# A change to a kernel

A Trainium2 kernel in raw Bass. Each change is traced through the code before it is run; then its result is given, and at the end why.

## The inputs

From the reference program:

~~~python
kernel_name = 'mk_early_fusion_embed_d1_tok_img512_r4_f5a298'
~~~

The reference program's inputs, by name, type and shape:

~~~text
x: float32 [64, 3, 224, 224]
x_txt: int32 [64, 128]
L0_tok_W: float32 [128, 2352]
L0_tok_b: float32 [128]
L0_tok_class_token: float32 [1, 128]
L0_tok_pos_embed: float32 [65, 128]
L0_txt_W: float32 [128, 5]
L0_txt_b: float32 [128]
L0_attn_w_qkv: float32 [384, 128]
L0_attn_w_proj: float32 [128, 128]
L0_attn_b_proj: float32 [128]
L0_ffn_gate_Wk: float32 [128, 128]
L0_ffn_gate_bk: float32 [128]
L0_ffn_expert_queries: float32 [8, 128]
L0_ffn_Wqkv: float32 [8, 384, 128]
L0_ffn_bqkv: float32 [8, 384]
L0_ffn_Wo: float32 [8, 128, 128]
L0_ffn_bo: float32 [8, 128]
L0_ffn_g1: float32 [8, 128]
L0_ffn_be1: float32 [8, 128]
L0_ffn_W1: float32 [8, 512, 128]
L0_ffn_bf1: float32 [8, 512]
L0_ffn_W2: float32 [8, 128, 512]
L0_ffn_bf2: float32 [8, 128]
L0_ffn_g2: float32 [8, 128]
L0_ffn_be2: float32 [8, 128]
~~~

## The kernel

This version passes the check below. Parts that the changes do not touch are left out, as marked.

~~~python
from contextlib import ExitStack
import concourse.bass as bass
from concourse import mybir
F32 = mybir.dt.float32
F16 = mybir.dt.float16
BF16 = mybir.dt.bfloat16
I32 = mybir.dt.int32
ALU = mybir.AluOpType
ACT = mybir.ActivationFunctionType
AX = mybir.AxisListType.X
B = 64
D = 128
# ... lines 13 to 16 left out
SEQT = 128
# ... lines 18 to 21 left out
SEGS = 64
# ... lines 23 to 26 left out
UB = 8
NU = B // UB
UC = UB * NT
HC = UC // 2
# ... lines 31 to 33 left out
E = 8
F = 512
FCH = F // D
KP = 112
KJ = 3 * 28 * 28 // KP
SCALE = DH ** -0.5
# ... lines 40 to 45 stand in the diff
              bp=1, tokb=1, cls=1, txtb=1, gbk=1)
EATT = dict(wq=D, wk=D, wv=D, bq=1, bk=1, bv=1)
EFFN = dict(wo=D, w1=F, w2=F, pick=D, bo=1, g1=1, be1=1, bf1=FCH, bf2=1, g2=1)
def columns(block):
    at, out = 0, {}
    for name, n in block.items():
# ... lines 52 to 58 left out
def build(nc, x_in, xt_in, xr_in, const_in, shared_in, tokw_in, eatt_in, effn_in, out):
    with ExitStack() as ctx:
        def sb(name, shape, dt=F32):
            return ctx.enter_context(nc.sbuf_tensor(name, shape, dt))
        def sem(name):
            return ctx.enter_context(nc.semaphore(name))
# ... lines 65 to 90 left out
        sqf = sb("sqf", [128, UC])
        rs = sb("rs", [128, UC])
        rsf = sb("rsf", [128, UC])
        qf = sb("qf", [128, UC])
        kf = sb("kf", [128, UC])
        qh = sb("qh", [128, 2, UC], F16)
        ql = sb("ql", [128, 2, UC], F16)
        kh = sb("kh", [128, 2, UC], F16)
        kl = sb("kl", [128, 2, UC], F16)
# ... lines 100 to 118 left out
        pick16 = sb("pick16", [NPART * E, D], BF16)
# ... lines 120 to 122 left out
        x1 = sb("x1", [128, UC])
        g = sb("g", [128, 2, UC])
        acc = sb("acc", [128, UC])
# ... lines 126 to 133 left out
        gate_t16 = sb("gate_t16", [NPART * E, UC], BF16)
        htok = sb("htok", [NT, UB, D])
        outtext = sb("outtext", [SEQT, UB, D])
        pA = ctx.enter_context(nc.psum_tensor("pA", [128, 2, 512], F32))
        pB = ctx.enter_context(nc.psum_tensor("pB", [128, 2, 512], F32))
# ... lines 139 to 142 left out
        pAu, pBu = pA[:, :, 0:HC], pB[:, :, 0:HC]
# ... lines 144 to 153 left out
        s_effn = [sem(f"s_effn{i}") for i in range(2)]
# ... lines 155 to 172 left out
        f_w1 = [[sem(f"f_w1_{i}_{k}") for k in range(2)] for i in range(FCH)]
        f_ge = [[sem(f"f_ge_{i}_{k}") for k in range(2)] for i in range(FCH)]
        f_l1, f_l2, n1_l, n2_l = (sem(n) for n in ("f_l1", "f_l2", "n1_l", "n2_l"))
        f_w2p = [sem(f"f_w2p_{i}") for i in range(FCH)]
# ... lines 177 to 186 left out
        def ea(par, name, a=0, b=None):
            lo, hi = ACOL[name]
            return eatt[par][:, lo + a:(hi if b is None else lo + b)]
        def ef(par, name, a=0, b=None, p=128):
            lo, hi = FCOL[name]
            return effn[par][0:p, lo + a:(hi if b is None else lo + b)]
        def halves(t):
            return t.rearrange("p (k c) -> p k c", k=2)
        block = ctx.enter_context(nc.Block())
        @block.sync
        def _(sp):
            sp.dma_start(const[:, :], const_in).then_inc(s_const, 16)
            sp.dma_start(tokw[:, :, :], tokw_in).then_inc(s_tokw, 16)
            for hf in range(2):
                sp.dma_start(patches[:, hf], x_in[0, hf]).then_inc(s_patch[hf], 16)
            sp.dma_start(shared[:, :], shared_in).then_inc(s_shared, 16)
            sp.dma_start(text_i[:, :], xt_in).then_inc(s_text, 16)
            def unit(u, last):
# ... lines 205 to 207 left out
                def load_att(e):
                    sp.wait_ge(a_kf, u * 8 + max(e - 1, 0))
# ... lines 210 to 213 left out
                for e in range(E):
                    sp.wait_ge(f_acc, u * 8 + max(e - 1, 0))
                    sp.dma_start(effn[e % 2][:, :], effn_in[e]).then_inc(s_effn[e % 2], 16)
                    if e + 2 < E:
                        load_att(e + 2)
                    if e == 1 and not last:
                        for hf in range(2):
                            sp.wait_ge((e_mm0, e_mm1)[hf], u + 1)
                            sp.dma_start(patches[:, hf], x_in[bass.ds(u + 1, 1), hf].rearrange("a p k c -> (a p) k c")).then_inc(s_patch[hf], 16)
# ... lines 223 to 226 left out
            with sp.Fori(0, NU - 1) as u:
# ... lines 228 to 231 left out
        def _(pe):
            mm = nc.tensor.matmul
            def over_halves(psum, lhsT, rhs, start=True, stop=True):
                for k in range(2):
                    last = mm(psum[:, k, 0:HC], lhsT, halves(rhs)[:, k], start=start, stop=stop)
                return last
            def weigh_values(N, b, par):
                img = b % UB
                pe.wait_ge(pt_main, N + b + 1 + CREDIT)
                pe.wait_ge(pt_rest, N + b + 1 + CREDIT)
                pe.wait_ge(ctx_ready, N + b + CREDIT)
                for h in range(H):
                    s = 32 * (h // 2)
                    v = vtok[par][:, img * H // 2 + h // 2, 32 * (h % 2):32 * (h % 2) + 32]
                    last = mm(pP[s:s + 32, 1, 0:NT], v, probs_t[:, b % 2, h * NT:(h + 1) * NT],
                              start=(h % 2 == 0), stop=(h % 2 == 1), tile_position=(0, s))
                last.then_inc(ctx_done, 1)
            def transpose_probs(N, b):
                pe.wait_ge(norm_ready, N + b + 1 + CREDIT)
                pe.wait_ge(pt_main, N + b + CREDIT)
                pe.wait_ge(pt_rest, N + b + CREDIT)
                pe.wait_ge(ctx_ready, N + b - 1 + CREDIT)
                for j in reversed(range(RT)):
                    o = pP[0:NT, 0, j * RP:(j + 1) * RP] if j < PTL else pP[0:NT, 1, PR0:PR0 + RP]
                    last = nc.tensor.transpose(o, probs[0:RP, b % 4, j, 0:NT], cc("I", RP, 0, RP))
                last.then_inc(pt_done, 1)
            def scores(N, b, par):
                pe.wait_ge(qx_ready, N + b + 1 + CREDIT)
                pe.wait_ge(qxl_ready, N + b + 1 + CREDIT)
                pe.wait_ge(max_ready, N + b - 1 + CREDIT)
                mm(pS[:, b % 2, 0:RT * NT], ones16[0:3, :], lnn[:, b:b + 1, :].broadcast_to((3, RT, NT)), start=True, stop=False,
                   skip_group_check=True)
                for j in range(RT):
                    o = pS[:, b % 2, j * NT:(j + 1) * NT]
                    rows = slice(j * RP, j * RP + 128)
                    cols = slice(b * NT, (b + 1) * NT)
                    mm(o, qxh[:, b % 2, rows], kh[:, par, cols], start=False, stop=False, skip_group_check=True)
                    mm(o, qxh[:, b % 2, rows], kl[:, par, cols], start=False, stop=False, skip_group_check=True)
                    last = mm(o, qxl[:, b % 2, rows], kh[:, par, cols], start=False, stop=True, skip_group_check=True)
                last.then_inc(scores_done, 1)
            def project_qk(par):
                over_halves(pA, ea(par, "wq"), xn[:, :]).then_inc(a_q, 1)
                over_halves(pB, ea(par, "wk"), xn[:, :]).then_inc(a_k, 1)
            def project_v(par):
                for b in range(UB):
# ... lines 277 to 297 stand in the diff
                            mm(pA[:, 0, HC + D:HC + D + 1], cc("C"), ef(1 - par, "bo"), start=True, stop=True).then_inc(f_cw, 1)
# ... lines 299 to 323 stand in the diff
                                if c >= 1:
                                    pe.wait_ge(f_ge[c - 1][hf], G)
                                if c < FCH:
                                    mm(pA[:, hf, 0:HC], ef(1 - par, "w1", c * D, (c + 1) * D), halves(x1[:, :])[:, hf],
                                       start=True, stop=True).then_inc(f_w1[c][hf], 1)
                                if c >= 1:
                                    last = mm(pB[:, hf, 0:HC], ef(1 - par, "w2", (c - 1) * D, c * D), halves(g[:, (c - 1) % 2, :])[:, hf],
# ... lines 331 to 346 stand in the diff
            pe.wait_ge(s_init, 1)
            with pe.Fori(0, NU) as u:
                for hf in range(2):
                    pe.wait_ge(s_patch[hf], (u + 1) * 16)
                    if hf == 0:
                        pe.wait_ge(f_t, u * 8)
                        pe.wait_ge(o_te, u)
                    for j in range(KJ):
                        last = mm(pA[:, hf, 0:4 * NP], tokw[:, j, :], patches[:, hf, j, :], start=(j == 0), stop=(j == KJ - 1))
                    last.then_inc((e_mm0, e_mm1)[hf], 1)
                pe.wait_ge(u_oh, u + 1)
                pe.wait_ge(o_xe, u)
                pe.wait_ge(f_rg, u * 8)
                for k in range(2):
                    last = mm(pB[0:SEGS, k, 0:4 * NTP], segof[:, :], onehot[:, 4 * k:4 * k + 4, :].rearrange("p b t -> p (b t)"),
# ... lines 362 to 369 left out
                over_halves(pB, cc("C"), hA[:, :, :].rearrange("p b t -> p (b t)")).then_inc(n1_c, 1)
                pe.wait_ge(n1_sq, u + 1)
                over_halves(pA, cc("J"), sq[:, :]).then_inc(n1_v, 1)
                pe.wait_ge(n1_x, u + 1)
                over_halves(pA, sc("wq"), xn[:, :]).then_inc(l_q, 1)
                over_halves(pB, sc("wk"), xn[:, :]).then_inc(l_k, 1)
                pe.wait_ge(l_qe, u + 1)
                for b in range(UB):
                    last = mm(pA[0:NT, b // 4, (b % 4) * D:(b % 4 + 1) * D], xn[:, b * NT:(b + 1) * NT], sc("wk"), start=True, stop=True)
# ... lines 379 to 381 left out
                for b in range(UB):
                    last = mm(pA[0:NT, b // 4, (b % 4) * D:(b % 4 + 1) * D], xn[:, b * NT:(b + 1) * NT], sc("wv"), start=True, stop=True)
                last.then_inc(l_v, 1)
                pe.wait_ge(u_cnt4, u + 1)
                for b in range(UB):
                    last = mm(pB[:, 0, b * SEGS:(b + 1) * SEGS], ktok[:, b * D:(b + 1) * D], count4[0:NT, b, :], start=True, stop=True)
# ... lines 388 to 391 left out
                NB = pe.snap(u * 72)
                LB = pe.snap(u * 8)
                for i in range(NSTEP):
                    b = i - 1
                    if 0 <= b < UB:
# ... lines 397 to 399 left out
                        pt = pB[0:SEGS, 0, 0:RT * RP // 2].bitcast(BF16)
# ... lines 401 to 404 left out
                    if 0 <= b < UB:
                        pe.wait_ge(l_selc, LB + b + 1)
                        pe.wait_ge(rden_ready, NB + b + CREDIT)
                        for j in range(RT):
                            last = mm(pB[:, 1, j * NTP:(j + 1) * NTP], chosen_t[:, j * RP:j * RP + 128], count_t[:, b, :], start=True, stop=True)
                        last.then_inc(l_w, 1)
                    b = i - 3
                    if 0 <= b < UB:
                        weigh_values(NB, b, 1)
# ... lines 414 to 417 left out
                    if b < UB:
# ... lines 419 to 423 left out
                        mm(pA[:, b % 2, 0:RT * RW], ones16[0:1, :], sentinel[:, :, :].rearrange("p j w -> p (j w)"),
                           start=True, stop=False, skip_group_check=True)
                        for j in range(RT):
                            rows = slice(j * RP, j * RP + 128)
                            mm(pA[:, b % 2, j * RW:(j + 1) * RW], qxf[:, b % 2, rows], klm[:, b, NTP:NTP + RW],
# ... lines 429 to 432 left out
                over_halves(pA, sc("wp"), cx[:, 1, :, :].rearrange("p b t -> p (b t)")).then_inc(l_pr, 1)
                pe.wait_ge(l_hb, u + 1)
                over_halves(pB, cc("C"), hB[:, :]).then_inc(n2_c, 1)
                pe.wait_ge(n2_sq, u + 1)
                over_halves(pA, cc("J"), sq[:, :]).then_inc(n2_v, 1)
                pe.wait_ge(n2_x, u + 1)
                over_halves(pA, sc("gwk"), xn[:, :]).then_inc(g_key, 1)
                pe.wait_ge(g_keye, u + 1)
                for j in range(RT):
                    last = mm(pS[0:RP, 0, j * E:(j + 1) * E], qf[:, j * RP:(j + 1) * RP], sc("eq"), start=True, stop=True)
# ... lines 443 to 447 left out
                last.then_inc(g_gt, 1)
                pe.wait_ge(g_gte, 2 * u + 2)
                over_halves(pA, sc("be2", NPART * E), gate_t[:, :]).then_inc(g_b2, 1)
                pe.wait_ge(g_acc, u + 1)
                pe.wait_ge(s_eatt[0], u * 64 + 16)
# ... lines 453 to 464 stand in the diff
                for b in range(UB):
                    last = nc.tensor.transpose(pA[0:NT, b // 4, (b % 4) * D:(b % 4 + 1) * D], acc[:, b * NT:(b + 1) * NT], cc("I"))
                last.then_inc(o_t, 1)
                pe.wait_ge(o_te, u + 1)
                pe.wait_ge(u_oht, u + 1)
                for b in range(UB):
                    last = mm(pB[:, b // 4, (b % 4) * D:(b % 4 + 1) * D], onehot_t[:, b, :], htok[:, b, :], start=True, stop=True)
                last.then_inc(o_x, 1)
        @block.scalar
        def _(act):
            def A(out_, in_, f, **kw):
                return nc.scalar.activation(out_, in_, f, **kw)
            def evac_probs(N, b):
                act.wait_ge(pt_done, N + b + 1 + CREDIT)
                act.wait_ge(ctx_done, N + b - 1 + CREDIT)
                A(probs_t[:, b % 2, 0:PTL * RP], pP[0:NT, 0, 0:PTL * RP], ACT.Copy).then_inc(pt_main, 1)
                A(probs_t[:, b % 2, PTL * RP:RT * RP], pP[0:NT, 1, PR0:PR0 + RP], ACT.Copy).then_inc(pt_rest, 1)
            def evac_ctx(N, b, par, bias=True, last=False):
                act.wait_ge(ctx_done, N + b + 1 + CREDIT)
                if not last:
                    act.wait_ge(pt_done, N + b + 2 + CREDIT)
                kw = dict(bias=bvc[:, par:par + 1]) if bias else {}
                A(cx[:, par, b % UB, :], pP[:, 1, 0:NT], ACT.Identity, **kw).then_inc(ctx_ready, 1)
            def exps(N, b):
                act.wait_ge(max_ready, N + b + 1 + CREDIT)
                p = probs[0:RP, b % 4, :, 0:NT]
                A(p, p, ACT.Exp).then_inc(exp_done, 1)
            def project_q(G, par):
                act.wait_ge(a_q, G + 1)
                A(halves(qf[:, :]), pAu, ACT.Identity, bias=ea(par, "bq"), scale=1.0).then_inc(a_qf, 1)
            def project_k(G, par):
                act.wait_ge(a_kf, G + 1)
                A(kh[:, par, :], kf[:, :], ACT.Copy).then_inc(a_kh, 1)
            def spread(par):
                return vtok[par][:, :, :].rearrange("p q (a d) -> p q a d", a=4)[:, :, 0:4:3, :]
            def project_v(N, G, par):
                act.wait_ge(ctx_ready, N + CREDIT)
                A(bvc[:, par:par + 1], ea(par, "bv"), ACT.Copy).then_inc(a_bv, 1)
                act.wait_ge(a_bv, G + 1)
                act.wait_ge(a_v, G + 1)
                A(spread(par), pA[0:NT, :, :].rearrange("p k (q a d) -> p (k q) a d", a=2, d=DH), ACT.Copy).then_inc(a_ve, 1)
            def rstd(psum, buf, v, l, r, n):
                act.wait_ge(v, n)
# ... lines 508 to 554 stand in the diff
            act.wait_ge(s_const, 16)
            act.wait_ge(s_init, 1)
            act.preload_act_table_set(LN_EXP)
            with act.Fori(0, NU) as u:
                act.wait_ge(u_ln, u + 1)
                A(lnw[:, 2, :], lnw[:, 1, :], ACT.Ln).then_inc(u_lne, 1)
                act.wait_ge(n1_c, u + 1)
                A(halves(sq[:, :]), pBu, ACT.Square).then_inc(n1_sq, 1)
                rstd(pAu, rs, n1_v, n1_l, n1_r, u + 1)
                act.wait_ge(l_kt, u + 1)
                A(ktok[:, :].rearrange("p (k c) -> p k c", k=2), pA[0:NT, :, :], ACT.Copy).then_inc(l_kte, 1)
                act.wait_ge(l_v, u + 1)
                A(spread(1), pA[0:NT, :, :].rearrange("p k (q a d) -> p (k q) a d", a=2, d=DH), ACT.Copy).then_inc(l_ve, 1)
                act.wait_ge(l_kc, u + 1)
                A(klm[:, :, NTP:NTP + SEGS], pB[:, 0, :].rearrange("p (b m) -> p b m", b=UB), ACT.Copy).then_inc(l_kce, 1)
                NB = act.snap(u * 72)
                LB = act.snap(u * 8)
                for i in range(NSTEP):
                    b = i - 1
                    if 0 <= b < UB:
                        act.wait_ge(l_selt, LB + b + 1)
                        act.wait_ge(l_w, LB + b)
                        A(chosen_t[:, 0:RT * RP], pB[0:SEGS, 0, 0:RT * RP // 2].bitcast(BF16), ACT.Copy).then_inc(l_selc, 1)
                    if 0 <= i - 2 < UB:
                        evac_probs(NB, i - 2)
                    if 0 <= i - 3 < UB:
                        evac_ctx(NB, i - 3, 1, bias=False, last=(i - 3 == UB - 1))
                    b = i - 1
                    if 0 <= b < UB:
                        act.wait_ge(l_sm, LB + b + 1)
                        A(probs[0:RP, b % 4, :, :], probs[0:RP, b % 4, :, :], ACT.Exp).then_inc(exp_done, 1)
                act.wait_ge(n2_c, u + 1)
                A(halves(sq[:, :]), pBu, ACT.Square).then_inc(n2_sq, 1)
                rstd(pAu, rs, n2_v, n2_l, n2_r, u + 1)
                act.wait_ge(g_max, u + 1)
                A(gate[:, 1], gate[:, 0], ACT.Exp, scale=float(D) ** -0.5).then_inc(g_exp, 1)
                act.wait_ge(s_eatt[0], u * 64 + 16)
                G = act.snap(u * 8)
                project_q(G, 0)
# ... lines 594 to 604 stand in the diff
                act.wait_ge(s_out, u * 32)
                A(htok[:, :, :].rearrange("p (k b) d -> p k (b d)", k=2), pA[0:NT, :, :], ACT.Copy).then_inc(o_te, 1)
        @block.gpsimd
        def _(pool):
            pool.sem_inc(norm_ready, CREDIT)
            pool.sem_inc(qxl_ready, CREDIT)
            pool.wait_ge(s_init, 1)
            def norm(N, b, w):
                pool.wait_ge(rden_ready, N + b + 1 + CREDIT)
                p = probs[0:RP, b % 4, :, 0:w]
                nc.gpsimd.tensor_tensor(p, p, rden[0:RP, b % 4, :, None].broadcast_to((RP, RT, w)), ALU.mult).then_inc(norm_ready, 1)
            def mask_low(N, b, par):
                pool.wait_ge(scores_done, N + b - 1 + CREDIT)
# ... lines 618 to 623 stand in the diff
                        mask_low(N, i + 1, par)
                    elif next_weights is not None:
                        pool.wait_ge(a_ql, G + 2)
# ... lines 627 to 643 stand in the diff
        def _(dve):
            V = nc.vector
            for s in (qx_ready, scores_done, neg_ready, den_ready, max_ready, rden_ready, pt_done, ctx_done):
                dve.sem_inc(s, CREDIT)
            def bc(ap, dim, n):
                shape = list(ap.shape)
# ... lines 650 to 655 left out
            for ins in (
                lambda: V.tensor_copy(segof[:, :], cc("A")),
                lambda: V.tensor_copy(ident16[:, :], cc("I")),
                lambda: V.tensor_scalar(mask16[:, :, :].rearrange("p h t -> p (h t)"), cc("mask"), SCALE, None, ALU.mult),
                lambda: V.tensor_scalar(maskf[:, :, :].rearrange("p h t -> p (h t)"), cc("mask"), SCALE, None, ALU.mult),
# ... lines 661 to 674 left out
                lambda: V.tensor_scalar(hA[:, :, 0:1], bc(sc("pos", 128, 0, 1)[:, None, :], 1, UB), sc("cls"), None, ALU.mult),
                lambda: V.tensor_scalar(hA[:, :, T0:NT], bc(sc("txtw")[:, None, :], 1, UB), sc("txtb"), None, ALU.add),
# ... lines 677 to 681 left out
            def mask_high(N, b, par):
                dve.wait_ge(scores_done, N + b - 1 + CREDIT)
                c = b % UB * NT
                V.tensor_tensor(qxh[:, b % 2, 0:H * NT].rearrange("p (h t) -> p h t", h=H), mask16[:, :, :],
                                bc(qh[:, par, c:c + NT][:, None, :], 1, H), ALU.mult).then_inc(qx_ready, 1)
            def less_max(N, b):
# ... lines 688 to 692 left out
                V.tensor_tensor(probs[0:RP, b % 4, :, 0:NT], scores_b, bc(negmax[0:RP, b % 2, :, None], 2, NT), ALU.add)\
                    .then_inc(max_ready, 1)
            def denominators(N, b):
                dve.wait_ge(exp_done, N + b + 1 + CREDIT)
                V.tensor_reduce(den[0:RP, b % 4, :], probs[0:RP, b % 4, :, 0:NT], AX, ALU.add).then_inc(den_ready, 1)
                dve.wait_ge(den_ready, N + b + 1 + CREDIT)
                dve.wait_ge(norm_ready, N + b - 2 + CREDIT)
                V.reciprocal(rden[0:RP, b % 4, :], den[0:RP, b % 4, :]).then_inc(rden_ready, 1)
# ... lines 701 to 761 stand in the diff
                CH = dve.snap(u * NUCH)
                links = [0]
                def link(ins, own=False):
                    links[0] += 1
                    ins.then_inc(u_chain, 1)
# ... lines 767 to 778 left out
                for k in range(2):
                    last = V.tensor_tensor(count_t[:, 4 * k:4 * k + 4, :], pB[0:SEGS, k, 0:4 * NTP].rearrange("p (b t) -> p b t", b=4),
                                           bc(cc("MT", SEGS)[:, None, :], 1, 4), ALU.add)
                last.then_inc(u_cnt_t, 1)
                dve.wait_ge(u_n0, u + 1)
                V.scalar_tensor_tensor(count4[:, :, :], pS[0:NTP, 0, :].rearrange("p (b m) -> p b m", b=UB), 1.0 / SEGL,
                                       bc(cc("M4", NTP)[:, None, :], 1, UB), ALU.mult, ALU.add).then_inc(u_cnt4, 1)
                link(V.tensor_copy(lnw[:, 0, :], pS[0:3, 1, 0:UB * NCLS]))
                V.tensor_scalar(lnw[:, 1, :], lnw[:, 0, :], 1.0, None, ALU.max).then_inc(u_ln, 1)
                link(V.tensor_scalar(lnw[:, 3, :], lnw[:, 0, :], 0.5, -1e30, ALU.is_lt, ALU.mult))
                dve.wait_ge(u_lne, u + 1)
                link(V.tensor_tensor(lnw[:, 4, :], lnw[:, 2, :], lnw[:, 3, :], ALU.add))
                link(V.tensor_copy(lnpart[:, 0, :], lnw[:, 4, :]))
                link(V.tensor_tensor(lnw[:, 5, :], lnw[:, 4, :], lnpart[:, 0, :], ALU.subtract))
                link(V.tensor_copy(lnpart[:, 1, :], lnw[:, 5, :]))
                link(V.tensor_tensor(lnpart[:, 2, :], lnw[:, 5, :], lnpart[:, 1, :], ALU.subtract))
                link(V.tensor_scalar(lnw[:, 6, :], lnpart[:, 0, :], cc("I", 3, 0, 1), None, ALU.mult))
                link(V.scalar_tensor_tensor(lnw[:, 7, :], lnpart[:, 1, :], cc("I", 3, 1, 2), lnw[:, 6, :], ALU.mult, ALU.add))
                V.scalar_tensor_tensor(lnn[:, :, T0:NT], lnpart[:, 2, :].rearrange("p (b c) -> p b c", b=UB), cc("I", 3, 2, 3),
                                       lnw[:, 7, :].rearrange("p (b c) -> p b c", b=UB), ALU.mult, ALU.add).then_inc(u_lnn, 1)
                for hf in range(2):
                    dve.wait_ge((e_mm0, e_mm1)[hf], u + 1)
                    V.scalar_tensor_tensor(hA[:, 4 * hf:4 * hf + 4, 1:T0], pA[:, hf, 0:4 * NP].rearrange("p (b t) -> p b t", b=4),
                                           sc("tokb"), bc(sc("pos", 128, 1, 1 + NP)[:, None, :], 1, 4), ALU.add, ALU.mult)\
                        .then_inc(e_ev, 1)
                dve.wait_ge(n1_r, u + 1)
                V.tensor_tensor(halves(xn[:, :]), pBu, halves(rs[:, :]), ALU.mult).then_inc(n1_x, 1)
                dve.wait_ge(l_q, u + 1)
                V.tensor_copy(halves(qf[:, :]), pAu).then_inc(l_qe, 1)
                dve.wait_ge(l_k, u + 1)
                for k in range(2):
                    last = V.tensor_copy(klm[:, 4 * k:4 * k + 4, 0:NT], pB[:, k, 0:HC].rearrange("p (b t) -> p b t", b=4))
                last.then_inc(l_ke, 1)
                dve.wait_ge(l_qe, u + 1)
                NB = dve.snap(u * 72)
                LB = dve.snap(u * 8)
                TB = dve.snap(u * (8 * NLINK))
                def mask_f(b):
                    dve.wait_ge(scores_done, NB + b - 1 + CREDIT)
                    V.tensor_tensor(qxf[:, b % 2, 0:H * NT].rearrange("p (h t) -> p h t", h=H),
                                    maskf[:, :, :],
                                    bc(qf[:, None, b * NT:(b + 1) * NT], 1, H), ALU.mult).then_inc(qx_ready, 1)
# ... lines 821 to 828 left out
                def choose(b):
                    dve.wait_ge(scores_done, NB + b + 1 + CREDIT)
                    dve.sem_inc(passed_dve, 1)
                    for j in range(RT):
                        last = V.max(top8[0:RP, j, :], pA[0:RP, b % 2, j * RW:(j + 1) * RW])
                    tlink(last, own=True)
                    for j in range(RT):
                        last = V.match_replace(routed[0:RP, j, :], top8[0:RP, j, :], pA[0:RP, b % 2, j * RW:(j + 1) * RW], -3e38)
# ... lines 837 to 839 left out
                def key_counts(b):
                    return pB[0:RP, 1, 0:RT * NTP].rearrange("p (j t) -> p j t", j=RT)
                def scores_of_chosen(b):
                    dve.wait_ge(l_w, LB + b + 1)
                    s = pS[0:RP, b % 2, 0:RT * NTP].rearrange("p (j t) -> p j t", j=RT)
                    tlink(V.tensor_scalar(pen[0:RP, :, :], key_counts(b), 0.0, -1e30, ALU.is_equal, ALU.mult))
                    tlink(V.tensor_tensor(pen[0:RP, :, :], pen[0:RP, :, :], s, ALU.add))
# ... lines 847 to 849 left out
                    V.tensor_tensor(probs[0:RP, b % 4, :, :], pen[0:RP, :, :], bc(negmax[0:RP, b % 2, :, None], 2, NTP), ALU.add)\
                        .then_inc(l_sm, 1)
                def weigh(b):
                    p = probs[0:RP, b % 4, :, :]
                    dve.wait_ge(exp_done, NB + b + 1 + CREDIT)
                    V.tensor_tensor(p, p, key_counts(b), ALU.mult).then_inc(max_ready, 1)
                    dve.wait_ge(max_ready, NB + b + 1 + CREDIT)
                    V.tensor_reduce(den[0:RP, b % 4, :], p, AX, ALU.add).then_inc(den_ready, 1)
# ... lines 858 to 869 left out
                V.scalar_tensor_tensor(halves(hB[:, :]), pAu, sc("bp"), halves(hA[:, :, :].rearrange("p b t -> p (b t)")), ALU.add, ALU.add)\
                    .then_inc(l_hb, 1)
                dve.wait_ge(n2_r, u + 1)
                V.tensor_tensor(halves(xn[:, :]), pBu, halves(rs[:, :]), ALU.mult).then_inc(n2_x, 1)
                dve.wait_ge(g_key, u + 1)
                V.tensor_scalar(halves(qf[:, :]), pAu, sc("gbk"), None, ALU.add).then_inc(g_keye, 1)
# ... lines 876 to 878 left out
                V.tensor_tensor(gate[:, 0], s, bc(gate_s[:, 0, :, None], 2, E), ALU.add).then_inc(g_max, 1)
                dve.wait_ge(g_exp, u + 1)
                link(V.tensor_reduce(gate_s[:, 1, :], gate[:, 1], AX, ALU.add))
                link(V.reciprocal(gate_s[:, 2, :], gate_s[:, 1, :]))
                link(V.tensor_tensor(gall[:, :, 6:6 + E], gate[:, 1], bc(gate_s[:, 2, :, None], 2, E), ALU.mult), own=True)
# ... lines 884 to 892 left out
                V.scalar_tensor_tensor(gate[:, 2], gout[:, :, 6:6 + E], 0.0, gall[:, :, 6:6 + E], ALU.is_lt, ALU.mult).then_inc(g_msk, 1)
                dve.wait_ge(g_msk, u + 1)
                link(V.tensor_reduce(gate_s[:, 3, :], gate[:, 2], AX, ALU.add))
                link(V.tensor_scalar(gate_s[:, 4, :], gate_s[:, 3, :], 1e-9, None, ALU.add))
                V.reciprocal(gate_s[:, 5, :], gate_s[:, 4, :]).then_inc(g_rec, 1)
                dve.wait_ge(g_rec, u + 1)
                V.tensor_tensor(gate[:, 5], gate[:, 2], bc(gate_s[:, 5, :, None], 2, E), ALU.mult).then_inc(g_gated, 1)
                dve.wait_ge(g_gated, u + 1)
                link(V.tensor_copy(gpart[:, 0], gate[:, 5]))
                link(V.tensor_tensor(gate[:, 3], gate[:, 5], gpart[:, 0], ALU.subtract))
                link(V.tensor_copy(gpart[:, 1], gate[:, 3]))
                link(V.tensor_tensor(gpart[:, 2], gate[:, 3], gpart[:, 1], ALU.subtract))
# ... lines 905 to 909 left out
                dve.wait_ge(g_gte, 2 * u + 1)
                V.tensor_copy(gate_t16[:, :], gate_t[:, :]).then_inc(g_gte, 1)
                dve.wait_ge(g_b2, u + 1)
                V.tensor_tensor(halves(acc[:, :]), pAu, halves(hB[:, :]), ALU.add).then_inc(g_acc, 1)
                dve.wait_ge(s_eatt[0], u * 64 + 16)
# ... lines 915 to 928 stand in the diff
                dve.wait_ge(s_out, u * 32)
                V.tensor_copy(outtext[:, :, :].rearrange("p (k b) d -> p k (b d)", k=2), pB[:, :, :]).then_inc(o_xe, 1)
def kernel(**inputs):
    import numpy as np
    import concourse.bacc as bacc
# ... lines 934 to 945 left out
    A = np.zeros((SEQT, SEGS), f32)
    A[pos_of, seg_of] = 1
# ... lines 948 to 955 left out
    const = put(CCOL, CW, dict(
        C=np.eye(128, dtype=f32) - f32(1 / 128), J=np.full((128, 128), 1 / 128, f32), I=np.eye(128, dtype=f32),
        mask=np.repeat(mask, NT, axis=1), A=A, tcol=np.tile(tval, (128, 1)), M4=M / SEGL, MT=M.T, tval=tval[:, None]))
# ... lines 959 to 966 left out
    for e in range(E):
# ... lines 968 to 971 left out
        effn.append(put(FCOL, FW, dict(
            wo=a["L0_ffn_Wo"][e], w1=a["L0_ffn_W1"][e].T,
            w2=a["L0_ffn_W2"][e].T.reshape(FCH, D, D).transpose(1, 0, 2), pick=pick,
            bo=a["L0_ffn_bo"][e][:, None], g1=a["L0_ffn_g1"][e][:, None], be1=a["L0_ffn_be1"][e][:, None],
            bf1=a["L0_ffn_bf1"][e].reshape(FCH, D).T, bf2=a["L0_ffn_bf2"][e][:, None], g2=a["L0_ffn_g2"][e][:, None])))
# ... lines 977 to 986 left out
~~~

## The check

Each version is built for the chip and then run in the instruction-level simulator with its race detector on. The run must end, and the outputs must be finite and agree with the reference within bounds. A version can fail by a data race, a semaphore race, a deadlock, NaN or inf, wrong values, a read of memory that it has not written, or a refusal by the build. The simulator fills memory that was never written with NaN and refuses most reads of bytes that still belong to an earlier tile.

## Change 1, to the kernel above

~~~diff
--- before.py
+++ after.py
@@ -40,6 +40,7 @@
 LN_EXP = "natural_log_exp_and_others"
 EPS = 1e-5
 NSTEP = UB + 3
+WITHIN = {6: 1}
 NPART = 3
 CONST = dict(C=D, J=D, I=D, mask=H * NT, A=SEGS, tcol=NTP, M4=SEGS, MT=NTP, tval=1)
 SHARED = dict(wq=D, wk=D, wv=D, wp=D, gwk=D, eq=E, be2=D, pos=1 + NP, txtw=NCLS,
@@ -277,21 +278,30 @@
                     last = mm(pA[0:NT, b // 4, (b % 4) * D:(b % 4 + 1) * D], xn[:, b * NT:(b + 1) * NT], ea(par, "wv"),
                               start=True, stop=True)
                 last.then_inc(a_v, 1)
-            def body(N, G, par, next_weights, ffn_weights, att=True):
+            def gate_rows(G):
+                pe.wait_ge(f_l2, G)
+                pe.wait_ge(f_pick, G)
+                over_halves(pB, pick16[:, :], gate_t16[:, :]).then_inc(f_g, 1)
+            def body(N, G, par, next_weights, ffn_weights, att=True, closing=True):
+                ffn = ffn_weights is not None
+                def attend(i):
+                    if att:
+                        scores(N, i, par)
+                    if (-3 if ffn else 0) <= i - 3 < (UB if att else 0):
+                        weigh_values(N, i - 3, par if i >= 3 else 1 - par)
+                    if (-2 if ffn else 0) <= i - 2 < (UB if att else 0):
+                        transpose_probs(N, i - 2)
                 if att:
                     pe.wait_ge(a_kl, G + 1)
                     pe.wait_ge(a_kh, G + 1)
                     pe.wait_ge(a_ve, G + 1)
-                first = 0 if ffn_weights is None else -3
                 for i in range(UB):
-                    if att:
-                        scores(N, i, par)
-                    if first <= i - 3 < (UB if att else 0):
-                        weigh_values(N, i - 3, par if i >= 3 else 1 - par)
-                    if first <= i - 2 < (UB if att else 0):
-                        transpose_probs(N, i - 2)
-                    if i == 0:
-                        if ffn_weights is not None:
+                    if not (ffn and i in WITHIN):
+                        attend(i)
+                    if i == 0 and closing:
+                        gate_rows(G - 1)
+                    if i == 1:
+                        if ffn:
                             pe.wait_ge(s_effn[1 - par], ffn_weights)
                             pe.wait_ge(f_t, G - 1)
                             mm(pA[:, 0, HC:HC + D], ef(1 - par, "wo"), cc("C"), start=True, stop=True)
@@ -299,25 +309,25 @@
                         if next_weights is not None:
                             pe.wait_ge(s_eatt[1 - par], next_weights)
                             project_qk(1 - par)
-                    if i == 1 and next_weights is not None:
+                    if i == 2 and next_weights is not None:
                         pe.wait_ge(a_qf, G + 2)
-                        if ffn_weights is not None:
+                        if ffn:
                             pe.wait_ge(f_cwe, G)
                         project_v(1 - par)
-                    if ffn_weights is None:
+                    if not ffn:
                         continue
-                    if i == 2:
+                    if i == 3:
                         pe.wait_ge(ctx_ready, N + CREDIT)
                         pe.wait_ge(f_cwe, G)
                         if next_weights is not None:
                             pe.wait_ge(a_kf, G + 2)
                         over_halves(pB, cwo[:, 0:D], cx[:, 1 - par, :, :].rearrange("p b t -> p (b t)")).then_inc(f_wo, 1)
-                    elif i == 3:
+                    elif i == 4:
                         pe.wait_ge(f_sq1, G)
                         if next_weights is not None:
                             pe.wait_ge(a_ve, G + 2)
                         over_halves(pA, cc("J"), sqf[:, :]).then_inc(f_v1, 1)
-                    elif i == 4:
+                    elif i == 5:
                         pe.wait_ge(f_x1, G)
                         for c in range(FCH + 1):
                             for hf in range(2):
@@ -331,16 +341,16 @@
                                               start=(c == 1), stop=(c == FCH), skip_group_check=True)
                             if c >= 1:
                                 last.then_inc(f_w2p[c - 1], 1)
-                    elif i == 5:
+                            if att and c in WITHIN.values():
+                                attend([i for i in WITHIN if WITHIN[i] == c][0])
+                    elif i == 6:
                         pe.wait_ge(f_y2, G)
                         over_halves(pA, cc("C"), y[:, :]).then_inc(f_c2, 1)
-                    elif i == 6:
+                    elif i == 7:
                         pe.wait_ge(f_sq2, G)
                         over_halves(pB, cc("J"), sqf[:, :]).then_inc(f_v2, 1)
-                    elif i == 7:
-                        pe.wait_ge(f_l2, G)
-                        pe.wait_ge(f_pick, G)
-                        over_halves(pB, pick16[:, :], gate_t16[:, :]).then_inc(f_g, 1)
+                if not att:
+                    gate_rows(G)
             pe.wait_ge(s_const, 16)
             pe.wait_ge(s_tokw, 16)
             pe.wait_ge(s_shared, 16)
@@ -453,12 +463,14 @@
                 project_qk(0)
                 pe.wait_ge(a_qf, u * 8 + 1)
                 project_v(0)
-                body(pe.snap(u * 72 + 8), pe.snap(u * 8), 0, pe.snap(u * 64 + 16), None)
-                with pe.Fori(0, 3) as t:
-                    body(pe.snap(u * 72 + 16 + t * 16), pe.snap(u * 8 + 1 + t * 2), 1,
-                         pe.snap(u * 64 + t * 16 + 32), pe.snap(u * 64 + t * 16 + 16))
+                body(pe.snap(u * 72 + 8), pe.snap(u * 8), 0, pe.snap(u * 64 + 16), None, closing=False)
+                body(pe.snap(u * 72 + 16), pe.snap(u * 8 + 1), 1, pe.snap(u * 64 + 32), pe.snap(u * 64 + 16), closing=False)
+                with pe.Fori(0, 2) as t:
                     body(pe.snap(u * 72 + 24 + t * 16), pe.snap(u * 8 + 2 + t * 2), 0,
                          pe.snap(u * 64 + t * 16 + 32), pe.snap(u * 64 + t * 16 + 16))
+                    body(pe.snap(u * 72 + 32 + t * 16), pe.snap(u * 8 + 3 + t * 2), 1,
+                         pe.snap(u * 64 + t * 16 + 48), pe.snap(u * 64 + t * 16 + 32))
+                body(pe.snap(u * 72 + 56), pe.snap(u * 8 + 6), 0, pe.snap(u * 64 + 64), pe.snap(u * 64 + 48))
                 body(pe.snap(u * 72 + 64), pe.snap(u * 8 + 7), 1, None, pe.snap(u * 64 + 64))
                 body(pe.snap(u * 72 + 72), pe.snap(u * 8 + 8), 0, None, pe.snap(u * 64 + 64), att=False)
                 pe.wait_ge(f_acc, u * 8 + 8)
@@ -508,47 +520,52 @@
                 A(halves(buf[:, :]), psum, ACT.Ln, bias=epsc[:, 0:1]).then_inc(l, 1)
                 act.wait_ge(l, n)
                 A(buf[:, :], buf[:, :], ACT.Exp, scale=-0.5).then_inc(r, 1)
-            def gelus(G, par, ffn_weights):
-                act.preload_act_table_set("gelu_and_others")
-                act.wait_ge(s_effn[par], ffn_weights)
-                for c in range(FCH):
-                    if c >= 2:
-                        act.wait_ge(f_w2p[c - 2], G)
-                    for hf in range(2):
-                        act.wait_ge(f_w1[c][hf], G)
-                        A(halves(g[:, c % 2, :])[:, hf], pA[:, hf, 0:HC], ACT.Gelu, bias=ef(par, "bf1", c, c + 1)).then_inc(f_ge[c][hf], 1)
-                act.wait_ge(f_w2p[FCH - 1], G)
-                A(halves(z[:, :]), pBu, ACT.Gelu, bias=ef(par, "bf2")).then_inc(f_h2, 1)
-                act.preload_act_table_set(LN_EXP)
             def body(N, G, par, next_weights, ffn_weights, att=True):
-                first = 0 if ffn_weights is None else -3
+                ffn = ffn_weights is not None
+                def evacs(i):
+                    if (-2 if ffn else 0) <= i - 2 < (UB if att else 0):
+                        evac_probs(N, i - 2)
+                    if (-3 if ffn else 0) <= i - 3 < (UB if att else 0):
+                        evac_ctx(N, i - 3, par if i >= 3 else 1 - par, last=(not att and i == 2))
                 for i in range(UB):
-                    if first <= i - 2 < (UB if att else 0):
-                        evac_probs(N, i - 2)
-                    if first <= i - 3 < (UB if att else 0):
-                        evac_ctx(N, i - 3, par if i >= 3 else 1 - par, last=(not att and i == 2))
+                    if not (ffn and i in WITHIN):
+                        evacs(i)
+                    if ffn and i == 4:
+                        act.wait_ge(f_y, G)
+                        A(sqf[:, :], y[:, :], ACT.Square).then_inc(f_sq1, 1)
+                    if ffn and i == 5:
+                        rstd(pAu, rsf, f_v1, f_l1, f_r1, G)
                     if att:
                         exps(N, i)
                     if next_weights is not None:
-                        if i == 0:
+                        if i == 1:
                             act.wait_ge(s_eatt[1 - par], next_weights)
                             project_q(G + 1, 1 - par)
-                        elif i == 1:
+                        elif i == 2:
                             project_k(G + 1, 1 - par)
-                        elif i == 2:
+                        elif i == 3:
                             project_v(N, G + 1, 1 - par)
-                    if ffn_weights is None:
+                    if not ffn:
                         continue
-                    if i == 3:
-                        act.wait_ge(f_y, G)
-                        A(sqf[:, :], y[:, :], ACT.Square).then_inc(f_sq1, 1)
-                        rstd(pAu, rsf, f_v1, f_l1, f_r1, G)
-                    elif i == 4:
-                        gelus(G, 1 - par, ffn_weights)
-                    elif i == 5:
+                    if i == 5:
+                        act.preload_act_table_set("gelu_and_others")
+                        act.wait_ge(s_effn[1 - par], ffn_weights)
+                        for c in range(FCH):
+                            if c >= 2:
+                                act.wait_ge(f_w2p[c - 2], G)
+                            for hf in range(2):
+                                act.wait_ge(f_w1[c][hf], G)
+                                A(halves(g[:, c % 2, :])[:, hf], pA[:, hf, 0:HC], ACT.Gelu, bias=ef(1 - par, "bf1", c, c + 1))\
+                                    .then_inc(f_ge[c][hf], 1)
+                            if att and c in WITHIN.values():
+                                evacs([i for i in WITHIN if WITHIN[i] == c][0])
+                        act.wait_ge(f_w2p[FCH - 1], G)
+                        A(halves(z[:, :]), pBu, ACT.Gelu, bias=ef(1 - par, "bf2")).then_inc(f_h2, 1)
+                        act.preload_act_table_set(LN_EXP)
+                    elif i == 6:
                         act.wait_ge(f_c2, G)
                         A(halves(sqf[:, :]), pAu, ACT.Square).then_inc(f_sq2, 1)
-                    elif i == 6:
+                    elif i == 7:
                         rstd(pBu, rsf, f_v2, f_l2, f_r2, G)
             for s in (exp_done, pt_rest, pt_main, ctx_ready):
                 act.sem_inc(s, CREDIT)
@@ -594,11 +611,13 @@
                 project_k(G, 0)
                 project_v(act.snap(u * 72 + 8), G, 0)
                 body(act.snap(u * 72 + 8), act.snap(u * 8), 0, act.snap(u * 64 + 16), None)
-                with act.Fori(0, 3) as t:
-                    body(act.snap(u * 72 + 16 + t * 16), act.snap(u * 8 + 1 + t * 2), 1,
-                         act.snap(u * 64 + t * 16 + 32), act.snap(u * 64 + t * 16 + 16))
+                body(act.snap(u * 72 + 16), act.snap(u * 8 + 1), 1, act.snap(u * 64 + 32), act.snap(u * 64 + 16))
+                with act.Fori(0, 2) as t:
                     body(act.snap(u * 72 + 24 + t * 16), act.snap(u * 8 + 2 + t * 2), 0,
                          act.snap(u * 64 + t * 16 + 32), act.snap(u * 64 + t * 16 + 16))
+                    body(act.snap(u * 72 + 32 + t * 16), act.snap(u * 8 + 3 + t * 2), 1,
+                         act.snap(u * 64 + t * 16 + 48), act.snap(u * 64 + t * 16 + 32))
+                body(act.snap(u * 72 + 56), act.snap(u * 8 + 6), 0, act.snap(u * 64 + 64), act.snap(u * 64 + 48))
                 body(act.snap(u * 72 + 64), act.snap(u * 8 + 7), 1, None, act.snap(u * 64 + 64))
                 body(act.snap(u * 72 + 72), act.snap(u * 8 + 8), 0, None, act.snap(u * 64 + 64), att=False)
                 act.wait_ge(o_t, u + 1)
@@ -618,6 +637,12 @@
                 c = b % UB * NT
                 nc.gpsimd.tensor_tensor(qxl[:, b % 2, 0:H * NT].rearrange("p (h t) -> p h t", h=H), mask16[:, :, :],
                                         ql[:, par, c:c + NT][:, None, :].broadcast_to((128, H, NT)), ALU.mult).then_inc(qxl_ready, 1)
+            def low_q(G, par):
+                pool.wait_ge(a_qh, G + 1)
+                nc.gpsimd.tensor_tensor(ql[:, par, :], qf[:, :], qh[:, par, :], ALU.subtract).then_inc(a_ql, 1)
+            def low_k(G, par):
+                pool.wait_ge(a_kh, G + 1)
+                nc.gpsimd.tensor_tensor(kl[:, par, :], kf[:, :], kh[:, par, :], ALU.subtract).then_inc(a_kl, 1)
             def body(N, G, par, next_weights, ffn_weights, att=True):
                 for i in range(UB if att else 1):
                     if att and i + 1 < UB:
@@ -627,17 +652,28 @@
                         mask_low(N, UB, 1 - par)
                     if i >= 1 or ffn_weights is not None:
                         norm(N, i - 1, NT)
+                    if next_weights is not None:
+                        if i == 3:
+                            low_q(G + 1, 1 - par)
+                        elif i == 4:
+                            low_k(G + 1, 1 - par)
             with pool.Fori(0, NU) as u:
                 NB = pool.snap(u * 72)
                 for b in range(UB):
                     norm(NB, b, NTP)
                     pool.sem_inc(qxl_ready, 1)
+                low_q(pool.snap(u * 8), 0)
+                low_k(pool.snap(u * 8), 0)
                 pool.wait_ge(a_ql, u * 8 + 1)
                 mask_low(pool.snap(u * 72 + 8), 0, 0)
                 body(pool.snap(u * 72 + 8), pool.snap(u * 8), 0, True, None)
-                with pool.Fori(0, 3) as t:
-                    body(pool.snap(u * 72 + 16 + t * 16), pool.snap(u * 8 + 1 + t * 2), 1, True, True)
-                    body(pool.snap(u * 72 + 24 + t * 16), pool.snap(u * 8 + 2 + t * 2), 0, True, True)
+                body(pool.snap(u * 72 + 16), pool.snap(u * 8 + 1), 1, True, True)
+                with pool.Fori(0, 2) as t:
+                    body(pool.snap(u * 72 + 24 + t * 16), pool.snap(u * 8 + 2 + t * 2), 0,
+                         True, True)
+                    body(pool.snap(u * 72 + 32 + t * 16), pool.snap(u * 8 + 3 + t * 2), 1,
+                         True, True)
+                body(pool.snap(u * 72 + 56), pool.snap(u * 8 + 6), 0, True, True)
                 body(pool.snap(u * 72 + 64), pool.snap(u * 8 + 7), 1, None, True)
                 body(pool.snap(u * 72 + 72), pool.snap(u * 8 + 8), 0, None, True, att=False)
         @block.vector
@@ -701,61 +737,59 @@
             def project_q(G, par):
                 dve.wait_ge(a_qf, G + 1)
                 V.tensor_copy(qh[:, par, :], qf[:, :]).then_inc(a_qh, 1)
-                dve.wait_ge(a_qh, G + 1)
-                V.tensor_tensor(ql[:, par, :], qf[:, :], qh[:, par, :], ALU.subtract).then_inc(a_ql, 1)
             def project_k(G, par):
                 dve.wait_ge(a_k, G + 1)
                 V.tensor_scalar(halves(kf[:, :]), pBu, ea(par, "bk"), None, ALU.add).then_inc(a_kf, 1)
-            def project_k_low(G, par):
-                dve.wait_ge(a_kf, G + 1)
-                dve.wait_ge(a_kh, G + 1)
-                V.tensor_tensor(kl[:, par, :], kf[:, :], kh[:, par, :], ALU.subtract).then_inc(a_kl, 1)
-            def body(N, G, par, next_weights, ffn_weights, att=True):
+            def add_expert(G, par):
+                dve.wait_ge(f_g, G)
+                dve.wait_ge(f_r2, G)
+                V.tensor_tensor(halves(rsf[:, :]), pBu, halves(rsf[:, :]), ALU.mult).then_inc(f_rg, 1)
+                dve.wait_ge(f_rg, G)
+                V.tensor_tensor(halves(z[:, :]), pAu, halves(rsf[:, :]), ALU.mult).then_inc(f_t, 1)
+                dve.wait_ge(f_t, G)
+                V.scalar_tensor_tensor(acc[:, :], z[:, :], ef(par, "g2"), acc[:, :], ALU.mult, ALU.add).then_inc(f_acc, 1)
+            def body(N, G, par, next_weights, ffn_weights, att=True, closing=True):
+                ffn = ffn_weights is not None
                 for i in range(UB):
                     if att and i + 1 < UB:
                         mask_high(N, i + 1, par)
                     elif att and next_weights is not None:
+                        dve.wait_ge(a_qh, G + 2)
                         mask_high(N, UB, 1 - par)
-                    if (att and i >= 1) or (i == 0 and ffn_weights is not None):
+                    if (att and i >= 1) or (i == 0 and ffn):
                         denominators(N, i - 1)
-                    if i == 5 and ffn_weights is not None:
-                        dve.wait_ge(f_h2, G)
-                        V.tensor_tensor(y[:, :], z[:, :], x1[:, :], ALU.add).then_inc(f_y2, 1)
+                    if i == 5 and ffn:
+                        dve.wait_ge(f_r1, G)
+                        V.tensor_tensor(z[:, :], y[:, :], rsf[:, :], ALU.mult).then_inc(f_z, 1)
+                        dve.wait_ge(f_z, G)
+                        V.tensor_scalar(x1[:, :], z[:, :], ef(1 - par, "g1"), ef(1 - par, "be1"), ALU.mult, ALU.add).then_inc(f_x1, 1)
                     if att:
                         less_max(N, i)
-                    if i == 0:
+                    if i == 0 and closing:
+                        add_expert(G - 1, par)
+                    if i == 1:
                         if next_weights is not None:
                             dve.wait_ge(s_eatt[1 - par], next_weights)
                             project_k(G + 1, 1 - par)
-                        if ffn_weights is not None:
+                        if ffn:
                             dve.wait_ge(s_effn[1 - par], ffn_weights)
                             dve.wait_ge(f_cw, G)
                             if next_weights is not None:
                                 dve.wait_ge(a_qf, G + 2)
                             V.tensor_copy(cwo[:, :], pA[:, 0, HC:HC + D + 1]).then_inc(f_cwe, 1)
                             V.tensor_copy(pick16[:, :], ef(1 - par, "pick", p=NPART * E)).then_inc(f_pick, 1)
-                    elif i == 1 and next_weights is not None:
+                    elif i == 2 and next_weights is not None:
                         project_q(G + 1, 1 - par)
-                    elif i == 2 and next_weights is not None:
-                        project_k_low(G + 1, 1 - par)
-                    if ffn_weights is None:
+                    if not ffn:
                         continue
-                    if i == 2:
+                    if i == 3:
                         dve.wait_ge(f_wo, G)
                         V.scalar_tensor_tensor(halves(y[:, :]), pBu, cwo[:, D:D + 1], halves(xn[:, :]), ALU.add, ALU.add).then_inc(f_y, 1)
-                    elif i == 3:
-                        dve.wait_ge(f_r1, G)
-                        V.tensor_tensor(z[:, :], y[:, :], rsf[:, :], ALU.mult).then_inc(f_z, 1)
-                        dve.wait_ge(f_z, G)
-                        V.tensor_scalar(x1[:, :], z[:, :], ef(1 - par, "g1"), ef(1 - par, "be1"), ALU.mult, ALU.add).then_inc(f_x1, 1)
-                    elif i == 7:
-                        dve.wait_ge(f_g, G)
-                        dve.wait_ge(f_r2, G)
-                        V.tensor_tensor(halves(rsf[:, :]), pBu, halves(rsf[:, :]), ALU.mult).then_inc(f_rg, 1)
-                        dve.wait_ge(f_rg, G)
-                        V.tensor_tensor(halves(z[:, :]), pAu, halves(rsf[:, :]), ALU.mult).then_inc(f_t, 1)
-                        dve.wait_ge(f_t, G)
-                        V.scalar_tensor_tensor(acc[:, :], z[:, :], ef(1 - par, "g2"), acc[:, :], ALU.mult, ALU.add).then_inc(f_acc, 1)
+                    elif i == 6:
+                        dve.wait_ge(f_h2, G)
+                        V.tensor_tensor(y[:, :], z[:, :], x1[:, :], ALU.add).then_inc(f_y2, 1)
+                if not att:
+                    add_expert(G, 1 - par)
             NLINK = 4
             NUCH = 19
             with dve.Fori(0, NU) as u:
@@ -915,14 +949,16 @@
                 G = dve.snap(u * 8)
                 project_k(G, 0)
                 project_q(G, 0)
-                project_k_low(G, 0)
+                dve.wait_ge(a_qh, u * 8 + 1)
                 mask_high(dve.snap(u * 72 + 8), 0, 0)
-                body(dve.snap(u * 72 + 8), dve.snap(u * 8), 0, dve.snap(u * 64 + 16), None)
-                with dve.Fori(0, 3) as t:
-                    body(dve.snap(u * 72 + 16 + t * 16), dve.snap(u * 8 + 1 + t * 2), 1,
-                         dve.snap(u * 64 + t * 16 + 32), dve.snap(u * 64 + t * 16 + 16))
+                body(dve.snap(u * 72 + 8), dve.snap(u * 8), 0, dve.snap(u * 64 + 16), None, closing=False)
+                body(dve.snap(u * 72 + 16), dve.snap(u * 8 + 1), 1, dve.snap(u * 64 + 32), dve.snap(u * 64 + 16), closing=False)
+                with dve.Fori(0, 2) as t:
                     body(dve.snap(u * 72 + 24 + t * 16), dve.snap(u * 8 + 2 + t * 2), 0,
                          dve.snap(u * 64 + t * 16 + 32), dve.snap(u * 64 + t * 16 + 16))
+                    body(dve.snap(u * 72 + 32 + t * 16), dve.snap(u * 8 + 3 + t * 2), 1,
+                         dve.snap(u * 64 + t * 16 + 48), dve.snap(u * 64 + t * 16 + 32))
+                body(dve.snap(u * 72 + 56), dve.snap(u * 8 + 6), 0, dve.snap(u * 64 + 64), dve.snap(u * 64 + 48))
                 body(dve.snap(u * 72 + 64), dve.snap(u * 8 + 7), 1, None, dve.snap(u * 64 + 64))
                 body(dve.snap(u * 72 + 72), dve.snap(u * 8 + 8), 0, None, dve.snap(u * 64 + 64), att=False)
                 dve.wait_ge(o_x, u + 1)
~~~

### Trace

1. Hunks in order.
 - `WITHIN = {6: 1}`: step 6 of attention goes inside the FFN chunk loop after chunk 1.
 - PE body: `gate_rows` (pB, pick16, f_g) moves from i=7 to i=0 of the next body. wo/qk move to i=1, project_v to 2, wo·ctx to 3, J to 4, the w1/w2 loop to 5, C to 6, J to 7.
 - PE calls: bodies 0 and 1 get `closing=False`, the loop shrinks to 2 trips, and body 6 is peeled.
 - ACT body: the same shift, with f_sq1 at 4, rstd at 5, gelus at 5 and evacs(6) inside the loop. ACT calls are peeled alike.
 - Pool: new `low_q`, `low_k` (qf, qh, ql, kf, kh, kl; a_ql, a_kl) at i=3, i=4 and before the first body.
 - DVE: loses both low subtractions; `add_expert` moves to the next body; f_x1 moves to i=5 and f_y2 to i=6; calls are peeled.

2. Peeled counters. Body k should have N=72u+8+8k and G=8u+k.
 - Body 1: 16, 1. Loop t=0: 24, 2 and 32, 3. Loop t=1: 40, 4 and 48, 5. Body 6: 56, 6. Bodies 7 and 8: 64, 72.
 - Attention weights k+1 in slot (k+1)%2: body 1 needs the second load of slot 0, 32; body 2 the second of slot 1, 32; body 3 the third of slot 0, 48; body 5 gets 64; body 6 gets 64.
 - FFN expert k-1: body 2 gets 16, body 3 gets 32, body 4 gets 32, body 6 gets 48. All agree, and the four engines agree with each other.

3. Does the deferred close use the right expert slot? Body k runs expert k-1 from `effn[1 - par]`; expert k-2 sits in `effn[par]`, which `add_expert(G - 1, par)` reads. The final `add_expert(G, 1 - par)` in body 8 (par 0) reads slot 1, expert 7. SP refills a slot with expert e after f_acc reaches 8u+e-1, meaning expert e-2 has been added, so g2 is still there.
 Can SP stall? effn e needs f_acc 8u+e-1, reached in body e at i=0; it is wanted in body e+1 at i=1. `load_att(e + 2)` follows effn e and is wanted in body e+1 at i=1. No cycle. The rest of load_att is left out and unchanged.

4. PSUM across the boundary. At i=7 C-product stays in pA and variance in pB. Next i=0: `pe.wait_ge(f_l2, G)` with G-1 waits for the Ln read of pB, then gate_rows overwrites pB. DVE multiplies pB into rsf after f_g and f_r2, then pA into z. Can PE overwrite pA or pB first? Next writer is i=1, after `pe.wait_ge(f_t, G - 1)`; f_t follows f_rg. Every closing body has ffn, so that wait always stands. Bodies 0 and 1 close nothing; their project_qk follows a_kl and a_ve from the preceding projection.
 Does the DVE cwo copy collide with q being written into bank 0? It waits `a_qf, G + 2`, which follows project_q's matmuls. With no next weights, nothing is projected, and i=3 waits f_cwe. Closed.
 At i=3 pB is rewritten after a_kf; at i=4 pA after a_ve; at i=5 f_x1 covers the Ln of pA and the y read of pB; at i=6 f_y2 covers both gelu reads.

5. pick16, rsf, z, y, sqf. pick16 is rewritten by DVE at i=1, after add_expert waited f_g for G-1, so the matmul reading it finished. rsf: ACT rewrites it at i=5 after f_v1, which follows f_sq1, f_y and the DVE wait on f_t. z: the write giving f_z at i=5 waits f_r1, which follows f_v1, f_sq1 and f_y, and f_y comes from a DVE instruction issued after the acc update; ACT's z write follows f_w2p, hence f_x1. y: rewritten at i=3 after f_r2 of the former expert, later than f_c2. sqf: ACT waited f_v2 in rstd at i=7 before squaring at the next i=4. No overlap.

6. Pool as new reader of qf and kf. Who orders the next overwrite? ACT rewrites qf after a_q of the next body; PE gives that after `pe.wait_ge(a_kl, G + 1)`. Is low_q also finished then? Pool itself waits `a_ql, G + 2` before mask_low(UB), and PE's first scores wait qxl_ready, so a_ql is covered too. kf is rewritten after a_k, likewise behind a_kl. DVE's own qf read is behind a_qh, which low_q waits on.
 kl[1-par] is written at i=4 after a_kh; kh follows a_kf, a_k, and PE had completed the former body's scores by then: the Trainium skill says matmuls complete in program order. ql is read by mask_low only after the a_ql wait. Besides, both instructions work on the same 128 partitions, so each core reads its own share.
 Legality: SBUF operands only, F32 and F16 into the F16 tensor; Pool touches no PSUM. mask_high now has explicit a_qh waits, both G+2 in the body and u*8+1 before the first.

7. Deadlock through Pool. Pool at i=3 does mask_low(4), norm(2), then waits a_qh. DVE supplies a_qh at i=2, needing a_qf from ACT i=1, needing a_q from PE i=1. PE i=1 needs qxl(1), pt for step -2, norm(-1): Pool i=0 and ACT i=0. At i=4 low_k waits a_kh from ACT i=2. PE scores(5) need mask_low(5), Pool i=4, ahead of low_k. No back edge. In the prologue Pool does its eight norms first; DVE project_k and project_q and ACT project_q/k do not wait on ql or kl. Closed.

8. Middle trip, i=4 to 7. PE 4: scores(4), weigh(1), transpose(2), wait f_sq1. ACT 4: evacs(4) satisfied by those, f_y from DVE 3, then f_sq1, exps(4). PE 5: scores(5), weigh(2), transpose(3), f_v1 already issued, wait f_x1. ACT 5: evacs(5), rstd giving f_r1. DVE 5: mask_high(6), denominators(4), f_x1, less_max(5). ACT exps(5) then goes, and gelus start.
 PE after c=1 runs attend(6): qx(6) from DVE 5 before f_x1; qxl(6) and norm(4) from Pool 5; weigh(3) needs pt_main(3) and ctx_ready(2), both from ACT evacs(5). It needs nothing ACT does after gelu c=1. ACT's evacs(6) after c=1 needs pt_done(4) and ctx_done(3), both in attend(6). PE c=2 needs f_ge[1], already ahead. ACT c=2 needs f_w2p[0], ahead of attend(6). No cycle.
 DVE 6: denominators(5), less_max(6), f_h2, y2. ACT 6: exps(6), then f_c2. PE 6: f_y2, C. PE 7: scores(7), weigh(4), transpose(5), f_sq2. ACT 7: evacs(7), exps(7), rstd. The next body's gate_rows needs only that f_l2. Closed.

9. Does attend(6) disturb the open w2 group in pB? It writes pS and pP only; first-matmul clears stay within their bank, per the Trainium skill. Evacs in the gelu window use Copy and Identity; the Trainium skill lists copy and identity among fillers present in every set, and Exp comes only after LN_EXP returns.

10. Attention tail. vtok[1-par] and bvc[1-par] are rewritten at ACT 3, after weigh(-1) and evac_ctx(-1) at step 2 (`ctx_ready, N + CREDIT`). wo at PE 3 waits the same value, so cx[:, 1-par] is whole. In body 8 attend runs i=0..2 only, gate_rows(G-1) at 0 and gate_rows(G) at the end, matched by two add_experts; f_acc reaches 8u+8, which PE awaits before transposing acc. Eight closings per unit.

11. No fault remains. The riskiest new access is Pool's read of qf and kf against the next projection, closed by `pe.wait_ge(a_kl, G + 1)` together with the a_ql wait before mask_low. The forecast is a pass, with residual risk in left-out lines.

Verdict before the run: it passes the check (chance of passing: 87 in 100).

### Result

The version passed the check.

## Why change 1 passed

A near version failed with a data race:

~~~text
RaceCondition: Single-core race (core 0)
READ(qh) without proper synchronization with prior op WRITE(qh) which is DVE instruction #228, but this READ is only synchronized with DVE instructions through #226.
Prior Instruction I-5260 : DVE TensorCopy wait:S[a_qf]>=R[DVE_tmp_4828] out=[dt.float16@qh_set:[[1120, 128], [1, 560]]] in=[dt.float32@qf_set:[[560, 128], [1, 560]]]  update:S[a_qh]++1
Current Instruction I-5262 : DVE TensorTensor wait:S[scores_done]>=R[DVE_tmp_5075] out=[dt.float16@qxh_set:[[1152, 128], [1, 560]]] in=[dt.float16@mask16_set:[[560, 128], [1, 560]], dt.float16@qh_set:[[1120, 128], [0, 8], [1, 70]]] op=AluOpType.mult  update:S[qx_ready]++1
~~~

From that version to this one:

~~~diff
--- before.py
+++ after.py
@@ -755,4 +755,5 @@
                         mask_high(N, i + 1, par)
                     elif att and next_weights is not None:
+                        dve.wait_ge(a_qh, G + 2)
                         mask_high(N, UB, 1 - par)
                     if (att and i >= 1) or (i == 0 and ffn):
@@ -949,4 +950,5 @@
                 project_k(G, 0)
                 project_q(G, 0)
+                dve.wait_ge(a_qh, u * 8 + 1)
                 mask_high(dve.snap(u * 72 + 8), 0, 0)
                 body(dve.snap(u * 72 + 8), dve.snap(u * 8), 0, dve.snap(u * 64 + 16), None, closing=False)
~~~

The easiest place to break was the Vector engine's own read of `qh`. Before the change, `project_q` ran `dve.wait_ge(a_qh, G + 1)` because it also did the `ql` subtraction. That wait protected the later `mask_high` as well. The change moves the subtraction to Pool's `low_q` and takes the wait with it, so the first `mask_high` would follow the `qh` copy with no wait on it.

The version keeps the order with two new lines: `dve.wait_ge(a_qh, u * 8 + 1)` before the first `mask_high`, and `dve.wait_ge(a_qh, G + 2)` before `mask_high(N, UB, 1 - par)`.

The near version lacks both. Its message names the pair: I-5260, the DVE copy that writes `qh` and increments `a_qh`, and I-5262, a DVE TensorTensor reading `qh` that waits only on `scores_done`. The reader is synchronized through DVE #226, the write is #228. I-5262 stands close behind the copy, so it is likely the first `mask_high`, right after `project_q(G, 0)`; the message does not say which call. The in-body `mask_high(N, UB, 1 - par)` waits for the `scores_done` of step 6, whose scores need Pool's `mask_low(6)`, issued after `low_q` has waited on `a_qh`; by that chain it looks ordered even without its own line, but this was not run alone.

The rule comes from the message and a skill page: order on the Vector queue does not make a same-engine read after a write safe, and the Trainium skill's VectorE page measured stale reads on trn2.

The trace in hindsight. The forecast was right. Step 6 decided it, in one sentence: "mask_high now has explicit a_qh waits, both G+2 in the body and u*8+1 before the first." Those are the two lines the near version lacks. The step did not say why they are needed, namely that the removed subtraction had carried the old wait; and step 11 ranked the Pool reads of `qf` and `kf` as riskiest instead. No step's conclusion is false, but some lists of waits are short: for example, step 8 says the next `gate_rows` "needs only that f_l2", while it also waits on `f_pick`, given by DVE at i=1 of the body before, and step 7 leaves out PE's wait on `f_t` at i=1, which DVE gives at i=0. The result settles, for the simulator, the doubts about the deferred `add_expert` and the order inside the chunk loop. The SP reload in step 3 rested partly on the left-out lines of `load_att`.

To carry over. When an instruction moves from the Vector engine to another engine and its semaphore wait goes with it, list the later Vector instructions that read the same bytes and check that each still waits for the write.
